# A change to a kernel

A Trainium2 kernel in raw Bass. Each change is traced through the code before it is run; then its result is given, and at the end why.

## The inputs

From the reference program:

~~~python
kernel_name = 'mk_decoder_preln_d1_seqx_r4_38fb36'
~~~

The reference program's inputs, by name, type and shape:

~~~text
x: float32 [8, 256, 256]
ctx_1024: float32 [8, 256, 256]
L0_attn_WA: float32 [256, 256]
L0_attn_WB: float32 [256, 256]
L0_attn_WAf: float32 [256, 256]
L0_attn_WBf: float32 [256, 256]
L0_attn_w1: float32 [1, 256]
L0_attn_w2: float32 [1, 256]
L0_attn_b: float32 [1]
L0_attn_Wc: float32 [1, 256]
L0_xattn_Wq: float32 [256, 256]
L0_xattn_Wk: float32 [256, 256]
L0_xattn_Wv: float32 [256, 256]
L0_ffn_norm_scale: float32 [256]
L0_ffn_w_router: float32 [8, 256]
L0_ffn_w_up: float32 [8, 1408, 256]
L0_ffn_w_down: float32 [8, 256, 704]
~~~

## The kernel

This version passes the check below. Parts that the changes do not touch are left out, as marked.

~~~python
import concourse.bass as bass
from concourse import mybir
from contextlib import ExitStack
P = 128
NBATCH = 8
SEQ = 256
D = 256
NT = NBATCH * SEQ // P
NE = 8
H = 704
HA = 512
HB = H - HA
NH = 6
HLAST = H - (NH - 1) * P
NHS = 2 * NH - 1
UPC = 2 * 2 * H
DNC = NH * D
DNH = DNC // 2
UP_SHIFT = 3 * H
DN_SHIFT = 3 * DNH // 2
NSLOT = 2 * NT + NE - 1
# ... lines 22 to 26 left out
WSCALE = 16384.0
def const_layout():
    out = []
    for names in ((("ident", P), ("ones", P), ("last", P), ("edge", 2), ("mhalf", NT), ("minus", NT)),
                  (("mask", 384), ("qcos", SEQ), ("qsin", 2 * SEQ), ("kcos", SEQ), ("ksin", 2 * SEQ)),
                  (("before", P), ("key", NT * NE), ("restart", P), ("steps", P), ("tileno", 40 * NE),
                   ("column", P), ("starts", NSLOT), ("tokno", 2 * NT), ("padrow", 1))):
        at, cols = {}, 0
# ... lines 35 to 39 left out
def build(nc, x, ctxT, wproj, wproj2, w1, w2, gbias, wq, wk, wv, nscale, wr, wup, wdn, consts, consts_b, consts2, xrow_hbm, out):
    fp32, fp16, bf16, i32 = mybir.dt.float32, mybir.dt.float16, mybir.dt.bfloat16, mybir.dt.int32
    ALU, ACT, AX = mybir.AluOpType, mybir.ActivationFunctionType, mybir.AxisListType
    ds = bass.ds
    (at_const, n_const), (at_const_b, n_const_b), (at_route, n_route) = const_layout()
    ctx = ExitStack()
    with ctx:
        def sb(name, shape, dt=fp32):
# ... lines 48 to 61 stand in the diff
        front = sb("front", [P, 2 * W1 + 3 * 512 + 2 + 2 * NE + 1])
        ident16 = sb("ident16", [P, P], fp16)
        small = sb("small", [P, 64 + 4 * NT + 22 + 88])
        take_idx = sb("take_idx", [P, NSLOT], i32)
        add_idx = sb("add_idx", [P, NSLOT], i32)
        dn_small = sb("dn_small", [P, 6 * NE])
        arena = sb("arena", [P, 8104])
        def view(base, lo, *shape):
            n = 1
            for s in shape:
                n *= s
            v = base[:, lo:lo + n]
            if len(shape) == 2:
                v = v.rearrange("p (a b) -> p a b", a=shape[0])
            if len(shape) == 3:
                v = v.rearrange("p (a b c) -> p a b c", a=shape[0], b=shape[1])
            return v
        def const(name):
            if name in at_const:
                lo, hi = at_const[name]
                return cst[:, lo:hi]
            lo, hi = at_const_b[name]
            return cst_b[:, lo:hi]
# ... lines 85 to 95 left out
        sqd, dfro, dn_scale, h_scale, y_scale, descale2 = (view(dn_small, NE * n, NE) for n in range(6))
        def route(name):
            lo, hi = at_route[name]
            return cst2[:, lo:hi]
# ... lines 100 to 122 left out
        up_scale = view(small, o + 4 * NE, 2 * NE)
        descale = view(small, o + 6 * NE, NE)
        ut = view(arena, 0, 4, W1)
        uT = view(arena, 2056, 4, W1)
        w1_s = view(arena, 3600, D)
        w2_s = view(arena, 3856, D)
# ... lines 129 to 134 stand in the diff
        u2 = view(arena, o + 1024, 2, D)
        u2T = view(arena, o + 1536, 2, SEQ)
        rot = view(arena, 0, 2, 2, SEQ)
        kr = view(arena, 1024, 2, 2, SEQ)
# ... lines 139 to 144 left out
        xrow = xrow_f[:, :].bitcast(fp16).rearrange("p (j n) -> p j n", j=2)
        assert 5504 + 512 <= o and 4112 + 2 * W1 + H <= 5332 and o + 2048 <= 8104
        sc = sb("sc", [P, NT, NE])
# ... lines 148 to 152 left out
        pick = view(arena, 128 * 11, 2 * P)
        vec = 128 * 14
        m1, km1, m2, km2, esum, rsum = (view(arena, vec + NT * n, NT) for n in range(6))
        posf = view(arena, vec + 8 * NT, 2 * NT)
        slot_col, slot_tile = (view(arena, vec + n * NT, NT).bitcast(fp16) for n in (10, 11))
# ... lines 158 to 164 stand in the diff
        in_tile = view(arena, o, NT * NSLOT).bitcast(fp16).rearrange("p (a n) -> p a n", n=NSLOT)
        o += NT * NSLOT
        marks = view(arena, o, NT * NSLOT).bitcast(fp16).rearrange("p (a n) -> p a n", n=NSLOT)
        o += NT * NSLOT
        in_col = view(arena, o, NT * P).bitcast(fp16).rearrange("p (a n) -> p a n", n=P)
        empty = view(arena, 0, NSLOT)
        assert o + NT * P <= 8104
        tile_e = view(arena, 5840, 40).bitcast(i32)[0:1]
        xs_row = view(arena, 0, 2, XROW)
        xs = view(arena, 0, 2 * XROW).bitcast(fp16).rearrange("p (s n) -> p s n", s=2)
        xsT = view(arena, 1120, 2, 2 * P).bitcast(fp16).rearrange("p s (c n) -> p s c n", c=4)
        sg = view(arena, 1728, H)
        hh = view(arena, 2432, H)
        hT = view(arena, 3136, H).bitcast(fp16).rearrange("p (c n) -> p c n", c=NHS)
        yt = view(arena, 3904, 2, D)
        hs = view(arena, 4416, H).bitcast(fp16)
        hs_high, hs_low_tail, hs_low4, hs_low = hs[:, 0:H], hs[:, H:H + HLAST], hs[:, H + HLAST:H + HLAST + P], hs[:, 2 * H - HA:2 * H]
        pair_scale = view(arena, 5120, NSLOT)
        bank = [ctx.enter_context(nc.psum_tensor(f"bank{i}", [P, 512], fp32)) for i in range(8)]
        s_cst = sem("constants_loaded")
        s_fw = sem("front_weights_loaded")
# ... lines 186 to 192 stand in the diff
        s_hi, s_lo = sem("weights_high_ready"), sem("weights_low_ready")
        s_wr = sem("router_weights_scaled")
        s_pad = sem("pad_rows_zeroed")
        s_cst2 = sem("routing_constants_loaded")
# ... lines 197 to 205 left out
        s_xu = sem("x_plus_u_ready")
# ... lines 207 to 220 left out
        s_x2s, s_out0 = sem("x2_plus_skip_ready"), sem("skip_stored")
# ... lines 222 to 227 left out
        s_prob, s_te = sem("probabilities_ready"), sem("tile_experts_ready")
# ... lines 229 to 243 left out
        def at(it, k, d):
            off = k - d
            return (it * 2 + off if off else it * 2), (it + off // 2 if off // 2 else it), off % 2
# ... lines 247 to 250 left out
        def live(r, d, n):
            return 0 <= r - d < n
        def steps(eng, step, n, lo, hi):
            for t in range(lo):
                step(t // 2, t % 2, t)
            if hi > lo:
                with eng.Fori(lo // 2, hi // 2) as it:
                    step(it, 0, lo)
                    step(it, 1, lo + 1)
# ... lines 260 to 287 stand in the diff
            def load_x(b):
                sp.dma_start(rows[:, 2 * b:2 * b + 2, :], x[b].rearrange("(j p) n -> p j n", p=P)).then_inc(s_x[b], 16)
            load_x(0)
            sp.dma_start(cst[:, :], consts).then_inc(s_cst, 16)
            for dst, src in ((w1_s, w1.partition_broadcast(P)), (w2_s, w2.partition_broadcast(P)), (wb_s[:, :, 0:D], wproj),
                             (wbf_s[:, :, 0:D], wproj2), (gb_s, gbias.partition_broadcast(P)), (ns_s, nscale)):
                sp.dma_start(dst, src).then_inc(s_fw, 16)
            def load_up(e):
                sp.dma_start(up_raw[:, e * UPC:(e + 1) * UPC], wup[e]).then_inc(s_upw[e], 16)
# ... lines 297 to 303 left out
            def load_ctx(b, slot):
                sp.dma_start(cT[:, slot], ctxT[ds(b, 1)].rearrange("o (c p) n -> p (o c) n", p=P)).then_inc(s_c[slot], 16)
            load_ctx(0, 0)
            load_ctx(1, 1)
# ... lines 308 to 335 stand in the diff
                    sp.dma_start(xrow_hbm[ds(b * SEQ, SEQ), 0:D].rearrange("(j p) n -> p j n", p=P),
                                 xrow_f[:, :].rearrange("p (j n) -> p j n", j=2)).then_inc(s_row, 16)
# ... lines 338 to 346 stand in the diff
                sp.wait_ge(s_xs[i % 2], 16 * (i // 2) + 16)
                if i >= 2:
                    sp.wait_ge(s_up, 3 * i - 3)
                sp.dma_start_transpose(xsT[:, i % 2], xs[:, i % 2, 0:4 * P]).then_inc(s_xsT[i % 2], 16)
        @block.scalar
        def _(act):
            act.wait_ge(s_cst, 16)
            nc.scalar.activation(ident16[:, :], ident, ACT.Copy).then_inc(s_sc, 1)
            def square(it, k, r, c):
                if live(r, 2, NE):
# ... lines 357 to 359 left out
                    if r > 2 or c:
                        act.wait_ge(s_sq, 2 * e + c)
                    nc.scalar.activation(squares, raw_chunk(e * 2 + c), ACT.Square, scale=ns_s[:, c:c + 1],
                                         accum_out=sq[:, ds(e * 2 + c, 1)]).then_inc(s_sq, 1)
            def step_a(it, k, r):
# ... lines 365 to 378 left out
                if live(r, 1, NBATCH):
# ... lines 380 to 383 left out
                    nc.scalar.activation(uT[:, 2 * slot:2 * slot + 2, 1:SEQ],
                                         bank[slot][:, :].rearrange("p (c n) -> p c n", c=2)[:, :, 1:SEQ],
                                         ACT.Copy).then_inc(s_uT, 1)
# ... lines 387 to 395 left out
            steps(act, step_a, A_STEPS[0], A_STEPS[0], A_STEPS[0])
            def high_parts(chunks):
                for n in chunks:
                    if n >= 2:
# ... lines 400 to 427 stand in the diff
                if not isinstance(b, int) or b > 0:
                    act.wait_ge(s_row, 16 * b)
                nc.scalar.activation(xrow[:, :, 0:D], xn, ACT.Copy).then_inc(s_xh, 1)
            def step_b(it, k, r):
                if 4 <= r <= NBATCH + 1:
                    high_parts(split_chunks(it, k, r))
                if 4 <= r <= NBATCH:
                    down_square(r - 1)
                if live(r, 0, NBATCH):
# ... lines 437 to 440 left out
                    for j in range(2):
                        last = nc.scalar.activation(u2[:, j], rows[:, ds(b * 2 + j, 1), :].squeeze(1), ACT.Identity,
                                                    bias=nb2[:, ds(b * 2 + j, 1)], scale=rstd2[:, ds(b * 2 + j, 1)])
                    last.then_inc(s_u2, 1)
                if live(r, 1, NBATCH):
# ... lines 446 to 451 left out
                    nc.scalar.activation(vt[:, slot], bank[4][:, :].rearrange("p (c n) -> p c n", c=2),
                                         ACT.Copy).then_inc(s_vt, 1)
                if live(r, 0, NBATCH):
# ... lines 455 to 458 left out
                    nc.scalar.activation(u2T, bank[0][:, :].rearrange("p (c n) -> p c n", c=2),
                                         ACT.Copy).then_inc(s_u2T, 1)
                if r in (2, 3):
                    high_parts(split_chunks(it, k, r))
                if live(r, 3, NBATCH):
# ... lines 464 to 467 left out
                    nc.scalar.activation(xnT, bank[1][:, :].rearrange("p (c n) -> p c n", c=2),
                                         ACT.Copy).then_inc(s_xnT, 1)
# ... lines 470 to 473 left out
                    for j in range(2):
                        row = rows[:, ds(b * 2 + j, 1), :].squeeze(1)
                        last = nc.scalar.activation(row, row, ACT.Identity, bias=nb3[:, slot, j:j + 1],
                                                    scale=ve3[:, slot, 0, j:j + 1])
# ... lines 478 to 482 left out
                if live(r, 4, NBATCH):
                    b, _, _ = at(it, k, 4)
                    act.wait_ge(s_rtr, b + 1)
                    nc.scalar.activation(sc[:, ds(b * 2, 2), :],
                                         bank[7][:, 0:2 * NE].rearrange("p (j e) -> p j e", j=2),
                                         ACT.Copy).then_inc(s_sc, 1)
                    if r == NBATCH + 1:
                        down_high(0, 2)
                    if r == NBATCH + 2:
                        down_high(2, DN_DRAIN)
                    if r == NBATCH + 3:
                        xn_high(b)
            steps(act, step_b, B_STEPS[0], B_STEPS[0], B_STEPS[0])
            down_high(DN_DRAIN, DN_DRAIN + 1)
# ... lines 497 to 503 stand in the diff
            def step_e(it, k, r):
                if live(r, 1, NSLOT):
                    i, _, _ = at(it, k, 1)
                    e = act.snap(act.value_load(tile_e[0:1, ds(i, 1)], min_val=0, max_val=NE - 1))
                if live(r, 3, NSLOT):
# ... lines 509 to 513 left out
                    nc.scalar.activation(yt[:, slot], bank[7][:, 0:D], ACT.Copy, scale=pair_scale[:, ds(i, 1)]).then_inc(s_yt, 1)
                if live(r, 1, NSLOT):
# ... lines 516 to 519 left out
                    nc.scalar.activation(sg[:, 0:HA], bank[0][:, 0:HA], ACT.Silu, scale=descale[:, ds(e, 1)]).then_inc(s_sg, 1)
                if live(r, 2, NSLOT):
                    i, _, _ = at(it, k, 2)
                    act.wait_ge(s_trh, i + 1)
# ... lines 524 to 529 stand in the diff
                    if r >= 2:
                        act.wait_ge(s_trh, i)
                    nc.scalar.activation(hs_high[:, 0:HA], hh[:, 0:HA], ACT.Copy).then_inc(s_hhi, 1)
                    act.wait_ge(s_up, 3 * i + 3)
                    if r >= 2:
                        act.wait_ge(s_h, 2 * i)
# ... lines 536 to 542 stand in the diff
            pool.memset(uT[:, :, SEQ:SEQ + 1], 0.0).then_inc(s_zero, 1)
            pool.memset(pad_zero[:, :], 0.0).then_inc(s_zero, 1)
            pool.wait_ge(s_zero, 2)
            pool.dma_start(out[PADROW:PADROW + P, :], pad_zero[:, :]).then_inc(s_pad, 16)
            pool.wait_ge(s_cst, 16)
            mhalf, minus = const("mhalf"), const("minus")
            def step_a(it, k, r):
                if live(r, 0, NBATCH):
# ... lines 551 to 554 left out
                    nc.gpsimd.tensor_tensor(nb1[:, slot], mv1[:, slot, :, 0], rstd1[:, slot], ALU.mult).then_inc(s_rstd, 1)
# ... lines 556 to 558 left out
                    nc.gpsimd.tensor_tensor(nb1[:, slot], nb1[:, slot], minus[:, 0:2], ALU.mult).then_inc(s_nb1, 1)
                if live(r, 1, NBATCH):
# ... lines 561 to 563 left out
                    nc.gpsimd.tensor_tensor(rows[:, ds(b * 2, 2), :], rows[:, ds(b * 2, 2), :], ut[:, 2 * slot:2 * slot + 2, 0:D],
                                            ALU.add).then_inc(s_xu, 1)
                if r >= NBATCH:
                    m, lo, hi = r - NBATCH, (0, NT - 4, NT - 2)[r - NBATCH], (NT - 4, NT - 2, NT)[r - NBATCH]
                    pool.wait_ge(s_ve2, hi // 2)
                    nc.gpsimd.tensor_tensor(rstd2[:, lo:hi], ve2[:, lo:hi], mhalf[:, 0:hi - lo], ALU.pow).then_inc(s_rstd2, 1)
                    pool.wait_ge(s_rstd2, 2 * m + 1)
                    nc.gpsimd.tensor_tensor(nb2[:, lo:hi], mean2[:, lo:hi], rstd2[:, lo:hi], ALU.mult).then_inc(s_rstd2, 1)
                    pool.wait_ge(s_rstd2, 2 * m + 2)
                    nc.gpsimd.tensor_tensor(nb2[:, lo:hi], nb2[:, lo:hi], minus[:, 0:hi - lo], ALU.mult).then_inc(s_nb2, (hi - lo) // 2)
# ... lines 574 to 576 left out
            def step_b(it, k, r):
# ... lines 578 to 580 left out
                if live(r, 1, NBATCH):
                    b, _, slot = at(it, k, 1)
                    for n, (bank_read, rotated, dst) in enumerate(((s_rk, s_kr, kr), (s_rq, s_qr, qr))):
# ... lines 584 to 586 left out
                        nc.gpsimd.tensor_tensor(dst[:, slot], dst[:, slot], rot[:, n], ALU.add).then_inc(rotated, 1)
                if live(r, 3, NBATCH):
                    b, _, _ = at(it, k, 3)
                    pool.wait_ge(s_xh, b + 1)
                    nc.gpsimd.tensor_tensor(xrow[:, :, D:2 * D], xn, xrow[:, :, 0:D], ALU.subtract).then_inc(s_xl, 1)
                if live(r, 2, NBATCH):
# ... lines 593 to 597 left out
                    nc.gpsimd.tensor_tensor(ve3[:, slot, 0], r34[:, slot, 0], const("ones")[:, 0:2], ALU.add)
                    nc.gpsimd.tensor_tensor(nb3[:, slot], mv3[:, slot, :, 0], r34[:, slot, 0], ALU.mult).then_inc(s_pp, 1)
                    pool.wait_ge(s_pp, 2 * b + 2)
                    nc.gpsimd.tensor_tensor(nb3[:, slot], nb3[:, slot], minus[:, 0:2], ALU.mult).then_inc(s_r34, 1)
            steps(pool, step_b, *B_STEPS)
            pool.wait_ge(s_rd, TILE_LINKS)
            nc.gpsimd.tensor_tensor(marks, in_tile, route("tokno").unsqueeze(2).broadcast_to([P, 2 * NT, NSLOT]),
                                    ALU.mult).then_inc(s_mark, 1)
            pool.wait_ge(s_out0, 16 * NBATCH)
            pool.wait_ge(s_pad, 16)
# ... lines 608 to 618 left out
            for i in range(NSLOT):
# ... lines 620 to 622 left out
                pool.indirect_dma_start(out=out, in_=yt[:, i % 2], in_offset=None,
                                        out_offset=bass.IndirectOffsetOnAxis(ap=add_idx[:, i:i + 1], axis=0),
                                        compute_op=ALU.add).then_inc(s_add, 16)
                if i + 4 < NSLOT:
                    take(i + 4)
            pool.wait_ge(s_add, 16 * NSLOT)
        @block.vector
        def _(dve):
# ... lines 631 to 635 left out
            def step_a(it, k, r):
                if live(r, 0, NBATCH):
# ... lines 638 to 651 left out
                    V.tensor_scalar(ve1[:, slot], mv1[:, slot, :, 1], 1e-5, None, ALU.add).then_inc(s_ve, 1)
                if r == 0:
                    dve.wait_ge(s_fw, 96)
                    for n, (w, ww) in enumerate(((wb_s, w1_s), (wbf_s, w2_s))):
                        for c in range(2):
                            last = V.tensor_tensor_reduce(out=bank[6 + n][:, c * D:(c + 1) * D], in0=w[:, c, 0:D], in1=ww,
                                                          scale=1.0, scalar=0.0, op0=ALU.mult, op1=ALU.add, accum_out=w[:, c, D:D + 1])
                    last.then_inc(s_col, 1)
                    dve.wait_ge(s_col, 1)
                    for c in range(2):
                        diagonal = wb_s[:, c, c * P:(c + 1) * P]
                        V.tensor_tensor(diagonal, diagonal, ident, ALU.subtract).then_inc(s_col, 1)
                    for j, (ww, we) in enumerate(((w1_s, w1_edge), (w2_s, w2_edge))):
                        V.tensor_scalar(we, ww, const("edge")[:, j:j + 1], None, ALU.mult).then_inc(s_col, 1)
                if live(r, 3, NBATCH):
# ... lines 667 to 684 left out
                    V.tensor_scalar(ve2[:, ds(b * 2, 2)], mv2[:, :, 1], 1e-5, None, ALU.add).then_inc(s_ve2, 1)
                if live(r, 1, NBATCH):
# ... lines 687 to 692 left out
                    for j, ww in enumerate((w1_edge, w2_edge)):
                        last = V.tensor_tensor_reduce(out=bank[6 + j][:, 0:D], in0=ut[:, 2 * slot + j, 0:D], in1=ww, scale=1.0, scalar=0.0,
                                                      op0=ALU.mult, op1=ALU.add, accum_out=edge_logit[:, slot, j:j + 1])
                    last.then_inc(s_uw, 1)
                    dve.wait_ge(s_uw, b + 1)
                    V.tensor_scalar(gate_bias[:, slot], edge_logit[:, slot], gb_s, None, ALU.add).then_inc(s_gb, 1)
            steps(dve, step_a, *A_STEPS)
            dve.wait_ge(s_fro, 1)
            V.tensor_reduce(fro, bank[1][:, 0:2 * NE].rearrange("p (e c) -> p e c", c=2), AX.X, ALU.add).then_inc(s_scl, 1)
# ... lines 702 to 704 left out
            for c in range(2):
                V.tensor_scalar(wr_s[:, c], wr_s[:, c], ns_s[:, c:c + 1], 1.0 / XSCALE, ALU.mult, ALU.mult).then_inc(s_wr, 1)
            dve.wait_ge(s_cstb, 16)
            def low_parts(chunks):
                for n in chunks:
                    dve.wait_ge(s_hi, n + 1)
                    if not isinstance(n, int) or n > 0:
                        dve.wait_ge(s_lo, n)
# ... lines 713 to 723 stand in the diff
                if r == NBATCH + 1:
                    dve.wait_ge(s_dfro, 1)
                    V.tensor_scalar(dfro, bank[3][:, 0:NE], 1e-37, None, ALU.max).then_inc(s_dscl, 1)
                if live(r, 2, NBATCH):
# ... lines 728 to 731 left out
                    V.tensor_tensor(retT, bank[5][:, 0:384], const("mask"), ALU.mult).then_inc(s_ret, 1)
                if live(r, 1, NBATCH):
                    b, _, slot = at(it, k, 1)
                    for n, (ready, rotated, read, used, dst, cos, sin) in enumerate((
                            (s_K, s_kr, s_rk, s_R, kr, const("kcos"), const("ksin")),
                            (s_Q, s_qr, s_rq, s_R, qr, const("qcos"), const("qsin")))):
                        src = bank[2 + n][:, :].rearrange("p (m n) -> p m n", m=2)
# ... lines 739 to 747 left out
                if r == 1:
# ... lines 749 to 754 left out
                    V.tensor_scalar(descale, inv_fro, WSCALE * XSCALE, None, ALU.mult).then_inc(s_scl, 1)
# ... lines 756 to 771 left out
                if live(r, 2, NBATCH):
                    b, _, slot = at(it, k, 2)
                    dve.wait_ge(s_O, b + 1)
                    V.tensor_tensor(rows[:, ds(b * 2, 2), :], bank[6][:, :].rearrange("p (j n) -> p j n", j=2),
                                    rows[:, ds(b * 2, 2), :], ALU.add).then_inc(s_x2, 1)
# ... lines 777 to 785 left out
                    V.tensor_scalar(ve3[:, slot, 0], mv3[:, slot, :, 1], 1e-5, None, ALU.add)
                    V.tensor_scalar(ve3[:, slot, 1], mv3[:, slot, :, 1], XN_VAR, XN_EPS, ALU.mult, ALU.add).then_inc(s_ve3, 1)
                if r in (2, 3, NBATCH + 1):
                    low_parts(split_chunks(it, k, r))
            steps(dve, step_b, *B_STEPS)
            done = [0]
            def link(ins):
                done[0] += 1
                ins.then_inc(s_rd, 1)
                dve.wait_ge(s_rd, done[0])
            def wide(v):
                return v.unsqueeze(2).broadcast_to([P, NT, NE])
            dve.wait_ge(s_cst2, 16)
# ... lines 799 to 804 stand in the diff
            link(V.tensor_tensor(dsc, sc[:, :, :], wide(m1), ALU.subtract))
            link(V.scalar_tensor_tensor(out=key1, in0=dsc, scalar=0.0, in1=key, op0=ALU.is_ge, op1=ALU.mult))
            link(V.tensor_reduce(km1, key1, AX.X, ALU.max))
            link(V.tensor_tensor(hot[:, 0], key1, wide(km1), ALU.is_equal))
            link(V.scalar_tensor_tensor(out=s2, in0=hot[:, 0], scalar=-1e30, in1=dsc, op0=ALU.mult, op1=ALU.add))
            link(V.tensor_reduce(m2, s2, AX.X, ALU.max))
            link(V.tensor_tensor(key2, s2, wide(m2), ALU.is_equal))
            link(V.tensor_tensor(key2, key2, key, ALU.mult))
            link(V.tensor_reduce(km2, key2, AX.X, ALU.max))
            link(V.tensor_tensor(hot[:, 1], key2, wide(km2), ALU.is_equal))
            both_ej, cum_ej, excl_ej = (v.rearrange("p (e j) -> p j e", e=NE) for v in (both, cum, excl))
            link(V.tensor_tensor(both_ej, hot[:, 0], hot[:, 1], ALU.add))
            link(V.tensor_tensor_scan(cum, route("restart"), both, 0.0, ALU.mult, ALU.add))
            link(V.tensor_tensor(excl, cum, both, ALU.subtract))
            assert done[0] == MARK_LINKS, done[0]
            dve.wait_ge(s_ex, 1)
            link(V.tensor_reduce(esum, ex, AX.X, ALU.add))
            link(V.reciprocal(rsum, esum))
            V.tensor_tensor(ex, ex, wide(rsum), ALU.mult).then_inc(s_prob, 1)
            down_low(DN_DRAIN, DN_COUNT)
            dve.wait_ge(s_cnt, 1)
# ... lines 826 to 834 stand in the diff
            link(V.tensor_tensor(pick.rearrange("p (n a) -> p n a", n=2), hot.rearrange("p n j e -> p n (j e)"),
                                 pos.unsqueeze(1).broadcast_to([P, 2, P]), ALU.mult))
            link(V.tensor_reduce(posf, pick.rearrange("p (n e) -> p n e", e=NE), AX.X, ALU.add))
            link(V.tensor_copy(posi, posf))
            link(V.tensor_scalar(posi, posi, P - 1, None, ALU.bitwise_and))
            link(V.tensor_copy(slot_col, posi))
            link(V.tensor_tensor(slot_tile, posf, slot_col, ALU.subtract))
            link(V.tensor_tensor(in_tile, slot_tile.unsqueeze(2).broadcast_to([P, 2 * NT, NSLOT]),
                                 starts.unsqueeze(1).broadcast_to([P, 2 * NT, NSLOT]), ALU.is_equal))
            assert done[0] == TILE_LINKS, done[0]
            dve.wait_ge(s_xl, NBATCH)
            dve.wait_ge(s_rtr, NBATCH)
            for n in range(4):
# ... lines 848 to 854 stand in the diff
            link(V.tensor_scalar(empty, table, 0.0, route("padrow"), ALU.is_equal, ALU.mult))
# ... lines 856 to 865 stand in the diff
            V.tensor_tensor(y_scale, y_scale, dn_scale, ALU.mult).then_inc(s_ysc, 1)
# ... lines 867 to 873 stand in the diff
                    i, _, _ = at(it, k, 1)
                    e_h = dve.snap(dve.value_load(tile_e[0:1, ds(i, 1)], min_val=0, max_val=NE - 1))
                if live(r, 0, NSLOT):
                    i, _, _ = at(it, k, 0)
                    e_pair = dve.snap(dve.value_load(tile_e[0:1, ds(i, 1)], min_val=0, max_val=NE - 1))
                if live(r, 2, NSLOT):
# ... lines 880 to 884 left out
                if live(r, 0, NSLOT):
                    i, half, slot = at(it, k, 0)
                    dve.wait_ge(s_xs[slot], 16 * half + 16)
                    V.tensor_tensor(pair_scale[:, ds(i, 1)], xs_row[:, slot, ds(e_pair + D, 1)], y_scale[:, ds(e_pair, 1)],
                                    ALU.mult).then_inc(s_ps, 1)
                if live(r, 1, NSLOT):
                    i, _, _ = at(it, k, 1)
                    for q, (src, cols) in enumerate(((bank[1][:, 0:HA], slice(0, HA)), (bank[2][:, HB:2 * HB], slice(HA, H)))):
# ... lines 893 to 896 left out
                        V.scalar_tensor_tensor(out=hh[:, cols], in0=src, scalar=h_scale[:, ds(e_h, 1)], in1=sg[:, cols],
                                               op0=ALU.mult, op1=ALU.mult).then_inc(s_h, 1)
                        dve.wait_ge(s_hhi, 2 * i + q + 1)
                        if r >= 2 and q == 0:
                            dve.wait_ge(s_trh, i)
                        if q == 0:
                            V.tensor_tensor(hs_low, hh[:, cols], hs_high[:, cols], ALU.subtract).then_inc(s_hlo, 1)
# ... lines 904 to 912 stand in the diff
            def transposes(dst, src):
                for c in range(2):
                    for j in range(2):
                        last = T.transpose(dst[:, c * SEQ + j * P:c * SEQ + (j + 1) * P], src(j, c), ident)
                return last
            pe.wait_ge(s_cst, 16)
            def project(slot, j):
                dst = bank[2 + 2 * slot + j][:, 0:W1]
                for c in range(2):
                    T.matmul(dst, uT[:, 2 * slot + c, j * P:(j + 1) * P], wb_s[:, c], start=c == 0, stop=False)
                for c in range(2):
                    last = T.matmul(dst, uT[:, 2 * slot + c, j * P + 1:(j + 1) * P + 1], wbf_s[:, c], start=False,
                                    stop=c == 1 and j == 0)
                if j == 1:
                    last = T.matmul(dst[:, 0:D], const("last"), ut[:, 2 * slot + j, 0:D], start=False, stop=True)
# ... lines 928 to 948 left out
            pe.wait_ge(s_sq, 2 * NE)
            T.matmul(bank[1][:, 0:2 * NE], const("ones"), sq, start=True, stop=True).then_inc(s_fro, 1)
# ... lines 951 to 968 left out
            def step_b(it, k, r):
# ... lines 970 to 1035 left out
                if r == NBATCH:
                    pe.wait_ge(s_sqd, NE)
                    pe.wait_ge(s_rq, NBATCH)
                    T.matmul(bank[3][:, 0:NE], const("ones"), sqd, start=True, stop=True).then_inc(s_dfro, 1)
            steps(pe, step_b, *B_STEPS)
            pe.wait_ge(s_rd, MARK_LINKS)
            T.matmul(bank[1][:, 0:NE], const("ones"), cum.rearrange("p (e j) -> p e j", e=NE)[:, :, NT - 1], start=True, stop=True)
            T.matmul(bank[0][:, 0:P], route("before"), both, start=True, stop=False)
            T.matmul(bank[0][:, 0:P], const("ones"), excl, start=False, stop=True).then_inc(s_cnt, 1)
            pe.wait_ge(s_mark, 1)
            for n in range(2 * NT):
                if n % 8 == 0:
# ... lines 1048 to 1060 stand in the diff
                        between()
                    last = T.matmul(bank[q][:, 0:n], xsT[:, slot, 2 * a + c],
                                    up_w[:, ds(w0 + c * UPC + w * 2 * H + lo, n)],
                                    start=m == 0, stop=m == len(products) - 1)
                last.then_inc(s_up, 1)
            def step_e(it, k, r):
                def load_down_expert():
                    load_expert("down", at(it, k, 2)[0], 2 * DNC)
                if live(r, 1, NSLOT):
                    i, half, slot = at(it, k, 1)
# ... lines 1071 to 1076 stand in the diff
                    up(i, slot, w_up, 0, 0, HA)
                if live(r, 2, NSLOT):
                    i, _, _ = at(it, k, 2)
                    pe.wait_ge(s_hhi, 2 * i + 2)
# ... lines 1081 to 1087 left out
                if live(r, 1, NSLOT):
                    i, _, slot = at(it, k, 1)
                    up(i, slot, w_up, 1, HA, HA, load_down_expert if live(r, 2, NSLOT) else None)
                if live(r, 1, NSLOT):
                    i, _, slot = at(it, k, 1)
                    if r >= 2:
                        pe.wait_ge(s_h, 2 * i)
                    up(i, slot, w_up, 2, 2 * HA, 2 * HB)
                if live(r, 2, NSLOT):
                    i, _, _ = at(it, k, 2)
# ... lines 1098 to 1105 stand in the diff
                        pe.wait_ge(s_yt, i)
                    y = bank[7][:, 0:D]
                    for c in range(NH - 1):
                        if c == 2 and k == 0 and 4 <= r < NSLOT:
                            load_expert("up", at(it, k, 0)[0], 2 * UPC)
                        T.matmul(y, hT[:, c], dn_at(w_dn, c, 0), start=c == 0, stop=False)
                        T.matmul(y, hT[:, c], dn_at(w_dn, c, 1), start=False, stop=False)
                        T.matmul(y, hT[:, NH if c == NH - 2 else NH + 1 + c], dn_at(w_dn, c, 0), start=False, stop=False)
                    T.matmul(y, hT[:, NH - 1], dn_at(w_dn, NH - 1, 0), start=False, stop=False)
                    T.matmul(y, hT[:, NH - 1], dn_at(w_dn, NH - 1, 1), start=False, stop=True).then_inc(s_y, 1)
            steps(pe, step_e, *E_STEPS)
def constants():
# ... lines 1118 to 1120 left out
    def put(arr, at, name, v):
        lo, hi = at[name]
# ... lines 1123 to 1131 left out
    base = (np.arange(0, D, 2, dtype=np.float32) + np.float32(0.4 * D)) / np.float32(1.4 * D)
    scale = base[:, None] ** (u[None] / np.float32(512.0))
# ... lines 1134 to 1144 left out
    put(b, at2, "steps", np.tile(np.arange(NT) * P, NE)[None])
    put(b, at2, "tileno", np.repeat(np.arange(40), NE)[None])
# ... lines 1147 to 1193 left out
~~~

## The check

Each version is built for the chip and then run in the instruction-level simulator with its race detector on. The run must end, and the outputs must be finite and agree with the reference within bounds. A version can fail by a data race, a semaphore race, a deadlock, NaN or inf, wrong values, a read of memory that it has not written, or a refusal by the build. The simulator fills memory that was never written with NaN and refuses most reads of bytes that still belong to an earlier tile.

## Change 1, to the kernel above

~~~diff
--- before.py
+++ after.py
@@ -48,14 +48,16 @@
             return ctx.enter_context(nc.sbuf_tensor(name, shape, dt))
         def sem(name):
             return ctx.enter_context(nc.semaphore(name))
-        expert_w = sb("expert_w", [P, NE * (UPC + DNC) + DN_SHIFT])
+        expert_w = sb("expert_w", [P, NE * (UPC + DNC)])
+        DN0, TEMP = NE * UPC, UP_SHIFT + (NE - 1) * UPC
         up_raw = expert_w[:, UP_SHIFT:UP_SHIFT + NE * UPC]
         up_w = expert_w[:, 0:NE * UPC].bitcast(fp16)
-        dn_raw = expert_w[:, NE * UPC:NE * (UPC + DNC)]
-        dn_w = expert_w[:, NE * UPC + DN_SHIFT:NE * (UPC + DNC) + DN_SHIFT].bitcast(fp16)
-        pad_zero = expert_w[:, NE * (UPC + DNC):NE * (UPC + DNC) + D]
-        dn_squares = expert_w[:, NE * (UPC + DNC) + DN_SHIFT - DNC // 2:NE * (UPC + DNC) + DN_SHIFT].bitcast(bf16)
-        assert UP_SHIFT <= 2 * DNC and D + DNC // 2 <= DN_SHIFT
+        dn_raw = expert_w[:, DN0 + DN_SHIFT:DN0 + DN_SHIFT + (NE - 1) * DNC]
+        dn_w = expert_w[:, DN0:DN0 + NE * DNC].bitcast(fp16)
+        dn_temp = expert_w[:, TEMP:TEMP + DNC]
+        dn_squares = [expert_w[:, lo:lo + DNC // 2].bitcast(bf16) for lo in (NE * (UPC + DNC) - DNC // 2, TEMP)]
+        pad_zero = expert_w[:, NE * (UPC + DNC) - DNC // 2 - D:NE * (UPC + DNC) - DNC // 2]
+        assert TEMP <= DN0 and TEMP + DNC <= DN0 + DN_SHIFT and DN_SHIFT <= DNC
         rows = sb("rows", [P, NT, D])
         cst = sb("cst", [P, n_const])
         cst_b = sb("cst_b", [P, n_const_b])
@@ -129,6 +131,8 @@
         wbf_s = view(arena, 4112, 2, W1)
         w1_edge = view(arena, 5332, D)
         w2_edge = view(arena, 5588, D)
+        up_late = rows[:, :, :].rearrange("p a n -> p (a n)")[:, 0:UPC]
+        dn_late = view(arena, 6056, DNC)
         squares = view(arena, 4112 + 2 * W1, 2 * H // 2).bitcast(bf16)
         o = 6056
         cT = view(arena, o, 2, 2, SEQ)
@@ -158,7 +162,7 @@
         posi = view(arena, vec + 18 * NT, 2 * NT).bitcast(i32)
         column, starts = view(arena, vec + 12 * NT, 64).bitcast(fp16), view(arena, vec + 16 * NT, 20).bitcast(fp16)[:, 0:NSLOT]
         o = vec + 20 * NT
-        ntile, ctile, base = (view(arena, o + NE * n, NE) for n in range(3))
+        ntile, base = view(arena, o, NE + 1), view(arena, o + 2 * NE, NE)
         tilef = view(arena, o + 3 * NE, 40)
         cmpt = view(arena, o + 3 * NE + 40, 40 * NE)
         o += 3 * NE + 40 + 40 * NE
@@ -186,7 +190,8 @@
         s_fwb, s_cstb = sem("stage_b_weights_loaded"), sem("stage_b_constants_loaded")
         s_upw = [sem(f"up_weights_loaded_{e}") for e in range(NE)]
         s_dnw = [sem(f"down_weights_loaded_{e}") for e in range(NE)]
-        s_dn_early = [sem("down_weights_0_loaded_early"), sem("down_weights_1_loaded_early")]
+        s_dn_temp = sem("last_down_weights_loaded_early")
+        s_up_late, s_dn_late = sem("last_up_weights_loaded_again"), sem("last_down_weights_loaded_again")
         s_sqd, s_dfro, s_dscl = sem("down_squares_summed"), sem("down_norm_ready"), sem("down_scale_step")
         s_dhi, s_dlo, s_ysc = sem("down_high_ready"), sem("down_low_ready"), sem("y_scale_step")
         s_sq, s_fro, s_scl = sem("squares_summed"), sem("norm_ready"), sem("weight_scale_step")
@@ -260,28 +265,34 @@
             for t in range(hi, n):
                 step(t // 2, t % 2, t)
         def raw_chunk(n):
+            if isinstance(n, int) and n >= 2 * NE - 2:
+                return up_late[:, (n - 2 * NE + 2) * 2 * H:(n - 2 * NE + 3) * 2 * H]
             return up_raw[:, ds(n * 2 * H, 2 * H)]
         def part(n, low):
             return up_w[:, ds(n * UPC + low * 2 * H, 2 * H)]
         def split_chunks(it, k, r):
-            if r in (1, 2, 3):
-                return [2 * r - 2, 2 * r - 1]
-            if 4 <= r < NBATCH:
-                return [it * 3 + 1, it * 3 + 2] if k else [it * 3]
-            return [2 * r - 4, 2 * r - 3] if NBATCH <= r < NBATCH + 2 else []
-        MARK_LINKS, TILE_LINKS = 16, 30
-        DN_DRAIN, DN_COUNT, DN_TABLE, DN_GATHER = 4, 7, 9, 15
+            return [at(it, k, 1)[0]] if live(r, 1, 2 * FRONT) else []
+        FRONT = 4
+        MARK_LINKS, TILE_LINKS = 16, 29
+        DN_DRAIN, DN_COUNT = 4, 7
+        UP_GATHER, DN_GATHER = 2 * FRONT + 2, 2 * FRONT + 2
+        UP_SLOT = {1: 10, 3: 11, 4: 12, 6: 13, 9: 14, 11: 15}
+        DN_SLOT = {2: [10], 5: [11], 7: [12, 13], 10: [14], 12: [15]}
+        DN_ORDER = (1, 2, NE - 1, 0, 3, 4, 5, 6)
         XN_VAR, XN_EPS = (1.0 + 1e-6) / XSCALE ** 2, 1e-5 * 1e-6 / XSCALE ** 2
         A_STEPS = (NBATCH + 3, 4, 8)
         B_STEPS = (NBATCH + 4, 4, 8)
         E_STEPS = (NSLOT + 3, 6, 38)
+        SPLIT_E_STEPS = (NSLOT + 3, 14, 38)
         def dn_part(m, low):
-            at_m = m * DNC + (0 if low else DNH)
+            at_m = m * DNC + (DNH if low else 0)
             return dn_w[:, at_m:at_m + DNH]
         def dn_raw_part(m):
+            if m >= 2 * NE - 2:
+                return dn_late[:, (m - 2 * NE + 2) * DNH:(m - 2 * NE + 3) * DNH]
             return dn_raw[:, m * DNH:(m + 1) * DNH]
         def dn_at(w0, c, low):
-            at_c = (c // 3) * DNC + (0 if low else DNH) + (c % 3) * D
+            at_c = (c // 3) * DNC + (DNH if low else 0) + (c % 3) * D
             return dn_w[:, ds(w0 + at_c, D)]
         @block.sync
         def _(sp):
@@ -308,28 +319,34 @@
             for dst, src in ((wk_s, wk), (wq_s, wq), (wv_s, wv), (wr_s, wr)):
                 sp.dma_start(dst, src).then_inc(s_fwb, 16)
             sp.dma_start(cst_b[:, :], consts_b).then_inc(s_cstb, 16)
-            def load_down(e, place, landed):
-                tail = place * DNC + (NH - 1) * D
-                sp.dma_start(dn_raw[:, place * DNC:tail], wdn[e][:, 0:(NH - 1) * D]).then_inc(landed, 16)
+            def load_down(e, dst, landed):
+                tail = (NH - 1) * D
+                sp.dma_start(dst[:, 0:tail], wdn[e][:, 0:tail]).then_inc(landed, 16)
                 for lo in (0, HLAST):
-                    sp.dma_start(dn_raw[lo:lo + HLAST, tail:tail + D], wdn[e][0:HLAST, (NH - 1) * D:DNC]).then_inc(landed, 16)
+                    sp.dma_start(dst[lo:lo + HLAST, tail:DNC], wdn[e][0:HLAST, tail:DNC]).then_inc(landed, 16)
+            def place(e):
+                return dn_raw[:, e * DNC:(e + 1) * DNC]
             sp.wait_ge(s_pad, 16)
-            for e in range(2):
-                load_down(e, NE - 1 - e, s_dn_early[e])
+            for e in (1, 2):
+                load_down(e, place(e), s_dnw[e])
             def step_b(it, k, r):
                 if 2 <= r < NBATCH:
                     b, _, slot = at(it, k, 0)
                     sp.wait_ge(s_V, b - 1)
                     load_ctx(b, slot)
-                if r < NE - 4:
-                    load_down(r + 2, r + 2, s_dnw[r + 2])
-                if r == NE - 4:
-                    sp.wait_ge(s_sqd, 2)
-                    for e in range(NE - 2, NE):
-                        load_down(e, e, s_dnw[e])
+                if r == 0:
+                    sp.wait_ge(s_sq, 2 * NE)
+                    load_down(NE - 1, dn_temp, s_dn_temp)
+                if r in (1, 2, 3, 4):
+                    e = (0, 3, 4, 5)[r - 1]
+                    load_down(e, place(e), s_dnw[e])
+                if r == 4:
+                    sp.wait_ge(s_sqd, 3)
+                    load_down(6, place(6), s_dnw[6])
                 if r == NBATCH:
                     sp.wait_ge(s_V, NBATCH)
                     sp.dma_start(cst2, consts2).then_inc(s_cst2, 16)
+                    load_down(NE - 1, dn_late, s_dn_late)
                 if live(r, 3, NBATCH):
                     b, _, _ = at(it, k, 3)
                     sp.wait_ge(s_xl, b + 1)
@@ -338,9 +355,8 @@
                     sp.wait_ge(s_x2s, b + 1)
                     sp.dma_start(out[ds(b * SEQ, SEQ), :].rearrange("(j p) n -> p j n", p=P), rows[:, ds(b * 2, 2), :]).then_inc(s_out0, 16)
             steps(sp, step_b, B_STEPS[0], B_STEPS[0], B_STEPS[0])
-            sp.wait_ge(s_lo, 2 * NE)
-            for e in (1, 0):
-                load_down(e, e, s_dnw[e])
+            sp.wait_ge(s_out0, 16 * NBATCH)
+            sp.dma_start(up_late, wup[NE - 1]).then_inc(s_up_late, 16)
             sp.wait_ge(s_prob, 1)
             sp.dma_start(xrow_hbm[:, D:XROW].rearrange("(j p) n -> p j n", p=P), ex).then_inc(s_probs, 16)
             for i in range(NSLOT):
@@ -400,28 +416,28 @@
                         act.wait_ge(s_lo, n - 1)
                     elif n == 0:
                         act.wait_ge(s_scl, 4)
+                    if n == 2 * NE - 2:
+                        act.wait_ge(s_up_late, 16)
                     nc.scalar.activation(part(n, 0), raw_chunk(n), ACT.Copy, scale=up_scale[:, ds(n, 1)]).then_inc(s_hi, 1)
             def down_square(n):
-                if n < 2:
-                    place, landed = NE - 1 - n, s_dn_early[n]
-                else:
-                    place, landed = n, s_dnw[n]
-                act.wait_ge(landed, 48)
+                e = DN_ORDER[n]
+                act.wait_ge(s_dn_temp if e == NE - 1 else s_dnw[e], 48)
                 if n:
                     act.wait_ge(s_sqd, n)
-                nc.scalar.activation(dn_squares, dn_raw[:, place * DNC:(place + 1) * DNC], ACT.Square, scale=1.0 / WSCALE,
-                                     accum_out=sqd[:, n:n + 1]).then_inc(s_sqd, 1)
+                else:
+                    act.wait_ge(s_pad, 16)
+                src = dn_temp if e == NE - 1 else dn_raw[:, e * DNC:(e + 1) * DNC]
+                nc.scalar.activation(dn_squares[n > 2], src, ACT.Square, scale=1.0 / WSCALE,
+                                     accum_out=sqd[:, e:e + 1]).then_inc(s_sqd, 1)
             def down_high(first, last):
-                for n in range(first, last):
-                    m = 2 * NE - 1 - n
-                    if n == 0:
+                for m in range(first, last):
+                    if m == 0:
                         act.wait_ge(s_dscl, 2)
-                        act.wait_ge(s_pad, 16)
                         act.wait_ge(s_sqd, NE)
-                    if m % 2 or n == 0:
-                        act.wait_ge(s_dnw[m // 2], 48)
-                    if n >= 2:
-                        act.wait_ge(s_dlo, n - 1)
+                    if m >= 2:
+                        act.wait_ge(s_dlo, m - 1)
+                    if m == 2 * NE - 2:
+                        act.wait_ge(s_dn_late, 48)
                     nc.scalar.activation(dn_part(m, 0), dn_raw_part(m), ACT.Copy,
                                          scale=dn_scale[:, m // 2:m // 2 + 1]).then_inc(s_dhi, 1)
             def xn_high(b):
@@ -497,7 +513,9 @@
             act.wait_ge(s_rd, 4)
             nc.scalar.activation(ex, dsc, ACT.Exp).then_inc(s_ex, 1)
             nc.scalar.activation(spare[:, 1:2], const("mhalf")[:, 0:1], ACT.Silu)
-            down_high(DN_DRAIN + 1, 2 * NE)
+            down_high(DN_DRAIN + 1, 2 * FRONT)
+            high_parts(range(2 * FRONT, UP_GATHER))
+            down_high(2 * FRONT, DN_GATHER)
             act.wait_ge(s_te, 1)
             act.wait_ge(s_scl, 6)
             act.wait_ge(s_ysc, 4)
@@ -524,6 +542,10 @@
                     if r >= 3:
                         act.wait_ge(s_y, i)
                     nc.scalar.activation(hT[:, 8:NHS], hT_bank[1], ACT.Copy).then_inc(s_hTb, 1)
+                if r in UP_SLOT:
+                    high_parts([UP_SLOT[r]])
+                for m in DN_SLOT.get(r, []):
+                    down_high(m, m + 1)
                 if live(r, 1, NSLOT):
                     i, _, slot = at(it, k, 1)
                     act.wait_ge(s_h, 2 * i + 1)
@@ -536,7 +558,7 @@
                     nc.scalar.activation(sg[:, HA:H], bank[2][:, 0:HB], ACT.Silu, scale=descale2[:, ds(e, 1)]).then_inc(s_sg, 1)
                     act.wait_ge(s_h, 2 * i + 2)
                     nc.scalar.activation(hs_high[:, HA:H], hh[:, HA:H], ACT.Copy).then_inc(s_hhi, 1)
-            steps(act, step_e, *E_STEPS)
+            steps(act, step_e, *SPLIT_E_STEPS)
         @block.gpsimd
         def _(pool):
             pool.memset(uT[:, :, 0:1], 0.0)
@@ -713,11 +735,10 @@
                     V.scalar_tensor_tensor(out=part(n, 1), in0=raw_chunk(n), scalar=up_scale[:, ds(n, 1)],
                                            in1=part(n, 0), op0=ALU.mult, op1=ALU.subtract).then_inc(s_lo, 1)
             def down_low(first, last):
-                for n in range(first, last):
-                    m = 2 * NE - 1 - n
-                    dve.wait_ge(s_dhi, n + 1)
-                    if n:
-                        dve.wait_ge(s_dlo, n)
+                for m in range(first, last):
+                    dve.wait_ge(s_dhi, m + 1)
+                    if m:
+                        dve.wait_ge(s_dlo, m)
                     V.scalar_tensor_tensor(out=dn_part(m, 1), in0=dn_raw_part(m), scalar=dn_scale[:, m // 2:m // 2 + 1],
                                            in1=dn_part(m, 0), op0=ALU.mult, op1=ALU.subtract).then_inc(s_dlo, 1)
             def step_b(it, k, r):
@@ -799,6 +820,7 @@
             dve.wait_ge(s_O, NBATCH)
             link(V.tensor_copy(column, route("column")))
             link(V.tensor_copy(starts, route("starts")))
+            V.memset(ntile[:, 0:1], 0.0)
             key = route("key").rearrange("p (j e) -> p j e", j=NT)
             dve.wait_ge(s_sc, NBATCH + 1)
             link(V.tensor_reduce(m1, sc[:, :, :], AX.X, ALU.max))
@@ -826,9 +848,9 @@
             link(V.tensor_tensor(pick[:, 0:P].rearrange("p (e j) -> p e j", e=NE),
                                  bank[1][:, 0:NE].unsqueeze(2).broadcast_to([P, NE, NT]),
                                  route("steps").rearrange("p (e j) -> p e j", e=NE), ALU.is_gt))
-            link(V.tensor_reduce(ntile, pick[:, 0:P].rearrange("p (e j) -> p e j", e=NE), AX.X, ALU.add))
-            link(V.tensor_tensor_scan(ctile, const("ones")[:, 0:NE], ntile, 0.0, ALU.mult, ALU.add))
-            link(V.tensor_tensor(base, ctile, ntile, ALU.subtract))
+            link(V.tensor_reduce(ntile[:, 1:NE + 1], pick[:, 0:P].rearrange("p (e j) -> p e j", e=NE), AX.X, ALU.add))
+            first_slot = route("tileno")[:, 0:NE * NE].rearrange("p (i e) -> p e i", e=NE)[:, 0]
+            link(V.tensor_tensor_scan(base, ntile[:, 0:NE], first_slot, 0.0, ALU.add, ALU.max))
             link(V.scalar_tensor_tensor(out=pos.rearrange("p (j e) -> p j e", j=NT), in0=base.unsqueeze(1).broadcast_to([P, NT, NE]),
                                         scalar=float(P), in1=bank[0][:, 0:P].rearrange("p (e j) -> p j e", e=NE),
                                         op0=ALU.mult, op1=ALU.add))
@@ -848,7 +870,7 @@
                 part_n = slice(8 * n, 8 * n + 8)
                 V.tensor_tensor(in_col[:, part_n], slot_col[:, part_n].unsqueeze(2).broadcast_to([P, 8, P]),
                                 column.unsqueeze(1).broadcast_to([P, 8, P]), ALU.is_equal).then_inc(s_col32, 1)
-            down_low(DN_COUNT, DN_TABLE)
+            down_low(DN_COUNT, 2 * FRONT)
             table = bank[2][:, 0:NSLOT]
             dve.wait_ge(s_tab, 1)
             V.tensor_scalar(take_idx[:, :], table, -1.0, 0.0, ALU.add, ALU.max)
@@ -856,10 +878,10 @@
             V.scalar_tensor_tensor(out=add_idx[:, :], in0=table, scalar=-1.0, in1=empty,
                                    op0=ALU.add, op1=ALU.add).then_inc(s_take, 1)
             link(V.tensor_tensor(cmpt[0:1].rearrange("p (i e) -> p i e", e=NE),
-                                 ctile[0:1].unsqueeze(1).broadcast_to([1, 40, NE]),
+                                 base[0:1].unsqueeze(1).broadcast_to([1, 40, NE]),
                                  route("tileno")[0:1].rearrange("p (i e) -> p i e", e=NE), ALU.is_le))
             link(V.tensor_reduce(tilef[0:1], cmpt[0:1].rearrange("p (i e) -> p i e", e=NE), AX.X, ALU.add))
-            V.tensor_scalar(tile_e[:, :], tilef[0:1], float(NE - 1), None, ALU.min).then_inc(s_te, 1)
+            V.tensor_scalar(tile_e[:, :], tilef[0:1], -1.0, None, ALU.add).then_inc(s_te, 1)
             dve.wait_ge(s_te, 1)
             V.scalar_tensor_tensor(out=y_scale, in0=inv_fro, scalar=256.0, in1=inv_fro, op0=ALU.mult, op1=ALU.mult).then_inc(s_ysc, 1)
             dve.wait_ge(s_ysc, 1)
@@ -867,7 +889,8 @@
             dve.wait_ge(s_ysc, 2)
             V.reciprocal(y_scale, y_scale).then_inc(s_ysc, 1)
             V.tensor_copy(descale2, descale).then_inc(s_ysc, 1)
-            down_low(DN_TABLE, DN_GATHER)
+            low_parts(range(2 * FRONT, UP_GATHER))
+            down_low(2 * FRONT, DN_GATHER)
             dve.wait_ge(s_ysc, 4)
             def step_e(it, k, r):
                 if live(r, 1, NSLOT):
@@ -904,9 +927,11 @@
                         else:
                             V.tensor_tensor(hs_low4, hh[:, HA:HA + P], hs_high[:, HA:HA + P], ALU.subtract)
                             V.tensor_tensor(hs_low_tail, hh[:, HA + P:H], hs_high[:, HA + P:H], ALU.subtract).then_inc(s_hlo, 1)
-                    if r == 1:
-                        down_low(DN_GATHER, 2 * NE)
-            steps(dve, step_e, *E_STEPS)
+                    if r in UP_SLOT:
+                        low_parts([UP_SLOT[r]])
+                    for m in DN_SLOT.get(r, []):
+                        down_low(m, m + 1)
+            steps(dve, step_e, *SPLIT_E_STEPS)
         @block.tensor
         def _(pe):
             T = nc.tensor
@@ -1048,13 +1073,14 @@
                     pe.wait_ge(s_col32, n // 8 + 1)
                 last = T.matmul(bank[2][:, 0:NSLOT], in_col[:, n], marks[:, n], start=n == 0, stop=n == 2 * NT - 1)
             last.then_inc(s_tab, 1)
-            pe.wait_ge(s_lo, 2 * NE)
             pe.wait_ge(s_dscl, 1)
             pe.wait_ge(s_te, 1)
             products = [(c, a, w) for c in range(2) for a, w in ((0, 0), (0, 1), (1, 0))]
             expert = {}
             def load_expert(name, i, scale):
-                expert[name] = pe.snap(pe.value_load(tile_e[0:1, ds(i, 1)], min_val=0, max_val=NE - 1) * scale)
+                e = pe.value_load(tile_e[0:1, ds(i, 1)], min_val=0, max_val=NE - 1)
+                expert[name + "_ready"] = pe.snap(e * 2 + 2)
+                expert[name] = pe.snap(e * scale)
             def up(i, slot, w0, q, lo, n, between=None):
                 for m, (c, a, w) in enumerate(products):
                     if m == 3 and between:
@@ -1071,6 +1097,7 @@
                     if k == 0 or r < 4:
                         load_expert("up", i, 2 * UPC)
                     w_up = expert["up"]
+                    pe.wait_ge(s_lo, expert["up_ready"])
                     pe.wait_ge(s_xsT[slot], 16 * half + 16)
                     if r >= 2:
                         pe.wait_ge(s_h, 2 * i - 1)
@@ -1098,8 +1125,7 @@
                     if not live(r, 1, NSLOT):
                         load_expert("down", i, 2 * DNC)
                     w_dn = expert["down"]
-                    if r == 2:
-                        pe.wait_ge(s_dlo, 2 * NE)
+                    pe.wait_ge(s_dlo, expert["down_ready"])
                     pe.wait_ge(s_hTa, i + 1)
                     pe.wait_ge(s_hTb, i + 1)
                     if r >= 3:
~~~

### Trace

1. Hunks in order.
 - `expert_w` loses `DN_SHIFT` columns. New are `DN0`, `TEMP`, `dn_temp`, a pair of `dn_squares`, and a moved `pad_zero`.
 - `up_late` (in `rows`) and `dn_late` (arena 6056) are added.
 - `ctile` goes and `ntile` has nine columns.
 - Semaphores: `s_dn_early` gives way to `s_dn_temp`, `s_up_late`, `s_dn_late`.
 - Chunk schedules, `DN_ORDER`, `SPLIT_E_STEPS` and the high/low order within a down part change.
 - SP loads, ACT squares and splits, and DVE splits are reordered.
 - `base` comes from an add/max scan; `tile_e` is a count minus one.
 - PE waits per expert instead of for everything.

2. Layout. UPC=2816, DNC=1536, DN0=22528, TEMP=21824. `up_raw` is 2112..24640, with expert 7 at 21824..24640. `dn_raw` expert e starts at 23680+1536e, so expert 0 is 23680..25216 and expert 6 is 32896..34432. The total is 34816. `dn_temp` is 21824..23360. The squares are 34048..34816 and 21824..22592. `pad_zero` is 33792..34048. The buffer shrank, so no space sum is due.

3. Does an early down load overwrite up weights? Experts 1 and 2 start at 25216, past 24640. `dn_temp` and expert 0 overlap raw up expert 7. SP waits `s_sq` for `2 * NE` at r=0 before both, and the norm squares are the only early readers of that raw data. Expert 6 overlaps `pad_zero` and the first squares: `s_pad` 16 and `s_sqd` 3 precede its load, and `n > 2` moves the later squares to TEMP. The square at n=3 waits `s_sqd` 3, after `dn_temp` was read at n=2. Closed.

4. In-place up splits. Raw chunk n is words 2112+1408n. `part(n,0)` is 1408n..1408n+704 and covers raw n-2; the wait is `s_lo` n-1. `part(n,1)` covers raw n-1, which DVE read earlier (`s_lo` n). Chunk 13 raw is 20416..21824 and ends at TEMP. `part(15,0)` is 21120..21824 and waits `s_lo` 14. `part(15,1)` is 21824..22528, the old squares area, long finished.

5. Down splits. Raw m is at DN0+1152+768m and the high part at DN0+768m, with the same geometry. `dn_part(0,0)` is 22528..22912, over the squares tail and `dn_temp`; `s_sqd` NE closes it. Part 15 is 34048..34816; its high half covers raw 13 and waits `s_dlo` 14. The removed `s_dnw` waits are held by `down_square`, where ACT waited for every expert 0..6. `dn_part` and `dn_at` swapped halves together.

6. Is `dn_late` free when loaded? It is 6056..7592, over `cT` and `u2`. At r=8 SP waits `s_V` NBATCH. `load_ctx` already relies on that count for `cT`, and the transposes of `u2` precede on PE, whose matmuls complete in program order by the Trainium skill's TensorE page. `u2T` starts at 7592. Routing arrays: `o` is 1792+320=2112, then 2496, 3120, 3744, so `in_col` ends at 5792; `tile_e` is at 5840; the expert stage ends at 5159. The place of `cst2` is among lines left out; its helper stands ahead of the arena views, and nothing printed puts it there.

7. Is `up_late` free? It takes 2816 of the 4096 columns of `rows`. SP waits `s_out0` 128, the full count of all eight stores, each behind `s_x2s`. ACT waits `s_up_late` 16 at n=14 and `s_dn_late` 48 at m=14; DVE reads only after `s_hi` or `s_dhi`.

8. Stage B counts. `split_chunks` gives chunk r-1 for r=1..8. In DVE's loop it=2 gives 3,4 and it=3 gives 5,6; r=8 gives 7. The calls at r=9 become empty. That is eight chunks, 0..7. SP at r=4 waits `s_sqd` 3; it loaded experts 1 and 2 before r=0 and `dn_temp` at r=0, so squares 0..2 need nothing later. Squares 3..7 need experts 0,3,4,5,6, all issued by r=4.

9. Between stages: ACT does m=4..7, chunks 8,9, then m=8,9. Chunk 9 waits `s_lo` 8, m=8 waits `s_dlo` 7, and m=9 waits `s_dlo` 8, met by `down_low(7,8)` before DVE's table step. No cycle.

10. Scan. `first_slot` takes column 8i of `tileno`, so it is 0..7. With `ntile[0]`=0 the scan gives base[e]=max(base[e-1]+n[e-1], e). The memset at word 2112 follows `s_O` 8, and many linked instructions precede its reader. One link was dropped, 30 to 29. Do gaps exceed 39 slots? If experts before e fill no more than e slots, the end is at most e+32+(8-e)-1=39. `tile_e` counts base<=i, at least 1 and at most 8, minus one: 0..7. Ties choose the last expert, skipping empty ones. Gap slots get the pad row.

11. Per-expert waits. Slot i has expert at most i, and its up step is r=i+1. Slot 4 needs chunks 8,9, done before the stage. Slot 5 (r=6) needs 10,11, done at r=1,3. Slot 6 (r=7) needs 12,13, done at r=4,6. Down: slot 5 (r=7) needs m 10,11 at r=2,5; slot 6 (r=8) needs 12,13 at r=7.

12. Does expert 7 deadlock? Its last chunk is at r=11 and its last down part at r=12, while a slot 7 holding it would need them at r=8,9. Each token picks two different experts, so expert 7 has at most 2048 of the 4096 pairs. The others hold at least 2048, so base[7] is at least 16 and its first up step is r=17. Closed by the routing itself.

13. ACT against DVE inside the stage: chunk 12 (r=4) waits `s_lo` 11, from DVE r=1. Chunk 15 (r=11) waits 14, from r=6. m=13 (r=7) waits `s_dlo` 12, from r=5. m=15 (r=12) waits 14, from r=7. All are backward. The loop starts at 14, so r=14,15 hit no table entry.

14. PE registers: `up_ready` is set with `up`. At k=1, r>=4 it comes from the preceding k=0 step, as the weight offset does. `down_ready` is set in `between`, before its use. Dropping the full `s_lo` wait leaves banks 0..2 guarded by `s_te`, which DVE raises after reading the table; bank 7's router read precedes it through `s_sc`.

15. Weighing: no fault was met. The riskiest access is PE reading expert weights while others are still being split; `pe.wait_ge(s_lo, expert["up_ready"])` and its down twin close it, with the max scan keeping progress possible. Residual doubt lies in the unprinted place of `cst2` and unprinted split calls. The forecast is a pass.

Verdict before the run: it passes the check (chance of passing: 80 in 100).

### Result

The version failed with a data race.

~~~text
RaceCondition: Single-core race (core 0)
READ(rows) without proper synchronization with prior op WRITE(rows) which is DVE instruction #149, but this READ is only synchronized with DVE instructions through #148.
Prior Instruction I-2279 : DVE TensorScalarPtr wait:S[x_plus_u_ready]>=6 out=[dt.float32@rows_set+2560:[[4096, 128], [1, 256]]] in=[dt.float32@bank4_set:[[512, 128], [1, 256]], dt.float32@small_set+42:[[238, 128], [1, 1]], dt.float32@rows_set+2560:[[4096, 128], [1, 256]]] op0=AluOpType.mult reverse0=False op1=AluOpType.add reverse1=False apply_transpose=False is_tensor_scalar_addr=False is_scalar_tensor_tensor=True is_tensor_tensor_scan=False negate_second_output=False 
Current Instruction I-408 : ACT Activation wait:S[squares_summed]>=15 out=[dt.bfloat16@arena_set+9256:[[16208, 128], [1, 1408]], dt.float32@small_set+189:[[238, 128], [1, 1]]] in=[dt.float32@rows_set+1408:[[4096, 128], [1, 1408]], 0, dt.float32@front_set+2053:[[2071, 128], [1, 1]], 0] func=ActivationFunctionType.Square  update:S[squares_summed]++1
~~~

## Trying a fix

The message names ACT's Square that waits `squares_summed` >= 15, so e = 7, c = 1, chunk 15. It reads rows+1408, the second half of `up_late`. The prior op is a DVE write of rows+2560, batch 5's stage A update, which this ACT read is not ordered behind. ACT's stage A is fully unrolled, so `e * 2 + c` is a plain integer and the new branch in `raw_chunk` sends chunks 14 and 15 to `up_late`. That copy is loaded only after `s_out0`; the squares must read the first copy in `up_raw`. Chunk 14 has the same slip, and its sum would be wrong. The splits do need `up_late`, so the repair belongs in the square's operand, not in `raw_chunk`. `down_square` already names its raw operand directly.

~~~diff
--- before.py
+++ after.py
@@ -376,5 +376,5 @@
                     if r > 2 or c:
                         act.wait_ge(s_sq, 2 * e + c)
-                    nc.scalar.activation(squares, raw_chunk(e * 2 + c), ACT.Square, scale=ns_s[:, c:c + 1],
+                    nc.scalar.activation(squares, up_raw[:, ds((e * 2 + c) * 2 * H, 2 * H)], ACT.Square, scale=ns_s[:, c:c + 1],
                                          accum_out=sq[:, ds(e * 2 + c, 1)]).then_inc(s_sq, 1)
             def step_a(it, k, r):
~~~

All sixteen squares again read what `load_up` brought. For expert 7 that is words 21824 to 24640, and SP waits `s_sq` for 16 before it loads `dn_temp` or expert 0 over them. No count or space changes. The splits of chunks 14 and 15 still read `up_late` behind `s_up_late`. What remains is a fault that this early stop hid, such as the place of `cst2` or a split call in left-out lines; a pass is more likely. Chance of passing: 81 in 100.

The patched version passed the check.

The pass confirms that the square's operand was the fault and that nothing else was hidden behind it in this check; the patched version was not run on a chip. The patch cures the fault. It adds no wait and gives up nothing of the change: both late splits still read `up_late` through `raw_chunk`. The helper still redirects integer indices 14 and 15, so the other place to mend is `raw_chunk` itself, with a separate helper for the splits.

## Why change 1 failed

The rule is that a reload may serve only the readers that come after it. It follows from the code: the norm needs the first copy of expert 7's up weights, the splits need the second. Before the change `raw_chunk` returned `up_raw` for every index, so its three callers, `square`, `high_parts` and `low_parts`, could share it.

On a chip the sum would be wrong too. The overview page of the Trainium skill calls unsynchronised access by two engines a real hazard, and even an ordered read would sum activations in place of weights. How far the outputs would move was not run; the scale may partly cancel.

The trace in hindsight. Step 3 went wrong. It said the norm squares are "the only early readers of that raw data" and counted `s_sq` as their protection, without evaluating `raw_chunk` after the edit for n=14 and 15.

Step 7 asked whether `up_late` is free, but checked only SP's load and the readers behind `s_up_late`. It never listed the callers of `raw_chunk`, of which `square` is a third and runs long before `s_out0`.

The printed call of `raw_chunk` in `square`, the new `isinstance(n, int)` branch and `steps(act, step_a, A_STEPS[0], A_STEPS[0], A_STEPS[0])` were enough to find it: at r=9, `live(r, 2, NE)` holds and e is r - 2, the integer 7.

The down side had no such fault, since `down_square` slices `dn_temp` or `dn_raw` directly. Step 15's "no fault was met" falls with step 3. Its doubts about `cst2` and the unprinted split calls did not come true in the run of the patched version.

To carry over. When a change redirects a shared address helper for some indices, list every caller and evaluate it at those indices, unrolled tail steps included, before asking when the new buffer is free.
